# A change to a kernel

A Trainium2 kernel in raw Bass. Each change is traced through the code before it is run; then its result is given, and at the end why.

## The inputs

From the reference program:

~~~python
kernel_name = 'mk_adaln_d1_jaxref_r8_0e0a1a'
~~~

The reference program's inputs, by name, type and shape:

~~~text
L0_attn_hidden_states: float32 [32, 256, 128]
L0_attn_w_q: float32 [32, 128]
L0_attn_w_k: float32 [32, 128]
L0_attn_w_v: float32 [32, 128]
L0_attn_w_o: float32 [128, 32]
L0_attn_gate: float32 [1]
L0_attn_memory: float32 [32, 32]
L0_attn_memory_norm: float32 [32]
L0_ffn_w_gate: float32 [8, 128]
L0_ffn_W1: float32 [8, 128, 512]
L0_ffn_b1: float32 [8, 512]
L0_ffn_W2: float32 [8, 512, 128]
L0_ffn_b2: float32 [8, 128]
L0_c: float32 [32, 128]
L0_wmod: float32 [128, 768]
~~~

## The kernel

This version passes the check below. Parts that the changes do not touch are left out, as marked.

~~~python
import concourse.bass as bass
from concourse import mybir
from contextlib import ExitStack
import numpy as np
def build_adaln_block(nc, A):
    f32, f16 = mybir.dt.float32, mybir.dt.float16
    i32, u32 = mybir.dt.int32, mybir.dt.uint32
    ALU, ACT, AX = mybir.AluOpType, mybir.ActivationFunctionType, mybir.AxisListType
    ds = bass.ds
    BATCH, SEQ, D = 32, 256, 128
    DM = 32
    E, FF = 8, 512
    TOK = 128
    TILES = BATCH * SEQ // TOK
    PAIRS = BATCH // 2
    PT = 4
    W = D + 1
    LN_EPS, CLIP = 1e-5, 1e-6
    GPAIRS = (7, 5, 4)
    GROUPS = len(GPAIRS)
    PAIRS_TO = [sum(GPAIRS[:g + 1]) for g in range(GROUPS)]
    GT = tuple(n * PT for n in GPAIRS)
    G0 = tuple(PT * n - m for n, m in zip(PAIRS_TO, GT))
    GTM = max(GT)
    SLOT, SH = 2 * TOK, 2
    RING = 4
    ST = tuple(2 * TOK * n // SLOT + E - 1 for n in GT)
    S0 = tuple(sum(ST[:g]) for g in range(GROUPS + 1))
    SLOTS = S0[-1]
    LAG = 6
    BODY = 2 * RING
    TURNS = SLOTS // BODY
    JT = 2 * TOK * GTM // 2 // SLOT
    CH = 4
    CHUNKS = TILES // CH
    YRING = 8
    LN1 = (0, 2 * PT, 6 * PT, TILES)
    NORMS = [0] + [n // PT for n in LN1[1:-1]]
    EARLY = 2
    LOOPED = 4
    ZS = 8
    ZERO0 = tuple(sum(-(-s // ZS) for s in ST[:g]) for g in range(GROUPS + 1))
    MIX0 = S0[1] // BODY + 2
    MIXED = TURNS - MIX0
    KB = FF // 128
    ctx = ExitStack()
    with ctx:
        def sb(name, shape, dt):
            return ctx.enter_context(nc.sbuf_tensor(name, shape, dt))
        def pb(name, shape, dt):
            return ctx.enter_context(nc.psum_tensor(name, shape, dt))
        def sem(name):
            return ctx.enter_context(nc.semaphore(name))
        X = sb("X", [128, TILES * D], f32)
        GA = sb("GA", [128, BATCH * D], f32)
        ROW = sb("ROW", [128, TILES * 2 * D], f16)
# ... lines 57 to 69 left out
        mn2 = sb("mn2", [4 * DM, 1], f32)
        gate = sb("gate", [128, 1], f32)
        gate_terms = sb("gate_terms", [128, 8], f32)
        wvo = sb("wvo", [128, D], f32)
        memo = sb("memo", [4 * DM, D], f32)
        MEMO = sb("MEMO", [4 * DM, PAIRS, W], f32)
        MR = sb("MR", [4 * DM, 2, W], f32)
        wgT = sb("wgT", [128, E], f32)
        stats1 = sb("stats1", [128, TILES * 6], f32)
        mean1 = sb("mean1", [128, TILES], f32)
        rstd1 = sb("rstd1", [128, TILES], f32)
        shift1 = sb("shift1", [128, TILES], f32)
        ln1_scratch = sb("ln1_scratch", [128, 6 * TILES], f32)
        bound = sb("bound", [128, 8], f32)
        bound_all = sb("bound_all", [128, 8], f32)
        x_scales = sb("x_scales", [128, 12], f32)
        ATT = sb("ATT", [128, 8 * PT * D], f32)
        def attention(n, m=1):
            return ATT[:, n * PT * D:(n + m) * PT * D]
        XN, HT = (attention(n, 2).rearrange("p (b c) -> p b c", b=2) for n in (0, 2))
        T1, XN2, H2T = (attention(n) for n in (4, 6, 7))
        RL = sb("RL", [128, SEQ], f32)
        EX = sb("EX", [128, SEQ], f32)
        SIG = sb("SIG", [128, 2, SEQ], f32)
        KT = sb("KT", [128, 2, SEQ], f32)
        VP = sb("VP", [128, 2, PT, W], f32)
        AM = sb("AM", [128, 2, 3 * TOK], f32)
        DN = sb("DN", [128, 8], f32)
        RC = sb("RC", [128, 8], f32)
        stats2 = sb("stats2", [128, PT * 6], f32)
        meanvar2 = sb("meanvar2", [128, PT, 2], f32)
        rstd2 = sb("rstd2", [128, 3, PT], f32)
        HH = sb("HH", [128, PT * TOK], f16)
        HL = sb("HL", [128, PT * TOK], f16)
        identh = sb("identh", [128, 128], f16)
        wgh = sb("wgh", [128, 2 * E], f16)
        tiny = sb("tiny", [128, 1], f32)
        RT = sb("RT", [128, 12, GTM * E], f32)
        RS = sb("RS", [128, 12, GTM], f32)
        RC16 = sb("RC16", [128, GTM * E], f16)
        CW = sb("CW", [128, 2, TILES], f32)
        POS = sb("POS", [128, 2 * TILES], u32)
        EXPT = sb("EXPT", [128, SLOTS], i32)
        slot_ends = sb("slot_ends", [128, 3, E], f32)
        CMP = sb("CMP", [128, max(ST) * E], f32)
        iotaf = sb("iotaf", [128, 512], f32)
        iota_e = sb("iota_e", [128, GTM * E], f32)
        iota_j = sb("iota_j", [128, E * JT], f32)
        iota_s = sb("iota_s", [128, max(ST) * E], f32)
        notfirst = sb("notfirst", [128, E * TILES], f32)
        upper = sb("upper", [128, 128], f16)
        onesh = sb("onesh", [128, 128], f16)
        WST = sb("WST", [128, 2, E * FF], f32)
        W1S, W2S = (WST[:, n, :].bitcast(f16) for n in range(2))
        WT = sb("WT", [128, 2 * FF], f32)
        WP = WT[:].bitcast(f16).rearrange("p (i c) -> p i c", i=2)
        WCHUNKS = WST[:].rearrange("p n c -> p (n c)")
        YG = ROW[:].bitcast(f32)
        b1T = sb("b1T", [128, E * KB], f32)
        b2B = sb("b2B", [128, E * D], f32)
        w_parts = sb("w_parts", [128, 4], f32)
        w_bound = sb("w_bound", [128, 4], f32)
        w_bound_all = sb("w_bound_all", [128, 4], f32)
        f_scales = sb("f_scales", [128, 20], f32)
        zero = sb("zero", [128, 2 * D], f16)
        flag = sb("flag", [1, CHUNKS], f32)
        XT = WT[:].bitcast(f16).rearrange("p (r c) -> p r c", r=4)
        G = attention(0, 4).rearrange("p (r c) -> p r c", r=2)
        GH, GL = (attention(n, 2).bitcast(f16).rearrange("p (r c) -> p r c", r=2) for n in (4, 6))
        YR = VP[:].rearrange("p a b c -> p (a b c)")[:, 0:RING * SH * D].rearrange("p (r c) -> p r c", r=RING)
        psX = pb("psX", [128, 512], f32)
        psQK = pb("psQK", [128, 512], f32)
        psV = pb("psV", [128, 512], f32)
        psA = pb("psA", [128, 2048], f32)
        psS, psP = psA[:, 0:1024], psA[:, 1024:2048]
        psH = pb("psH", [128, 512], f32)
        psU = [[psA[:, 0:512], psA[:, 512:1024]], [psV[:], psH[:]]]
        psD = [psP[:, 0:512], psP[:, 512:1024]]
        xg = [nc.dram_tensor(f"slot_rows{g}", [ST[g] * SLOT, 2 * D], f16).ap() for g in range(GROUPS)]
        yg = [nc.dram_tensor(f"slot_out{g}", [ST[g] * SLOT, D], f32).ap() for g in range(GROUPS)]
        gsc = nc.dram_tensor("gate_rows", [BATCH, 2 * D], f32).ap()
        c_in, small_in, wmod_in, w_in = sem("c_in"), sem("small_in"), sem("wmod_in"), sem("w_in")
        x_in = [sem(f"x_in{n}") for n in range(8)]
        gr_out, ga_in, gb_in = sem("gr_out"), sem("ga_in"), sem("gb_in")
        ones_ready, const_ready, iota_done, route_const = sem("ones_ready"), sem("const_ready"), sem("iota_done"), sem("route_const")
        tiny_ready = sem("tiny_ready")
        zero_ready, zeroed = sem("zero_ready"), [sem(f"zeroed{g}") for g in range(GROUPS)]
        setup_link = sem("setup_link")
        c_exp, g_exp, silu_ready = sem("c_exp"), sem("g_exp"), sem("silu_ready")
        mod_mm, prep_mm, ga_mm, memo_ready, fold_ready = (sem("mod_mm"), sem("prep_mm"), sem("ga_mm"), sem("memo_ready"),
                                                            sem("fold_ready"))
        mod_ready, gr_ready, w_ready = sem("mod_ready"), sem("gr_ready"), sem("w_ready")
        ln1_var, ln1_ln, ln1_exp, ln1_ready = sem("ln1_var"), sem("ln1_ln"), sem("ln1_exp"), sem("ln1_ready")
        mr_in = [sem(f"mr_in{j}") for j in range(2)]
        bnd_ready, bnd_all, wb_ready, wb_all = sem("bnd_ready"), sem("bnd_all"), sem("wb_ready"), sem("wb_all")
        ws_ready, ws_high, ws_low, ws_moved = sem("ws_ready"), sem("ws_high"), sem("ws_low"), [sem(f"ws_moved{i}") for i in range(2)]
        xn_ready, xn_turned, hT_ready = sem("xn_ready"), sem("xn_turned"), sem("hT_ready")
        qk_done, rl_link, er_ready, sig_ready, kt_ready = (sem("qk_done"), sem("rl_link"), sem("er_ready"),
                                                           sem("sig_ready"), sem("kt_ready"))
        v_done, vp_ready, sc_done, av_done = sem("v_done"), sem("vp_ready"), sem("sc_done"), sem("av_done")
        am_ready, am_side, mem_done = sem("am_ready"), sem("am_side"), sem("mem_done")
        rc_link, rc_ready, t1_ready, t2_ready = sem("rc_link"), sem("rc_ready"), sem("t1_ready"), sem("t2_ready")
        var_ready, ln2_ln, ln2_exp, newton_link = (sem("var_ready"), sem("ln2_ln"),
                                                               sem("ln2_exp"), sem("newton_link"))
        xn2_ready, xn2_turned, h2t_ready = sem("xn2_ready"), sem("xn2_turned"), sem("h2t_ready")
        hi_ready, lo_ready, lg_done = sem("hi_ready"), sem("lo_ready"), sem("lg_done")
        parts_turned, row_ready = sem("parts_turned"), sem("row_ready")
        route_step, z_ready, ez_ready, choice_ready = sem("route_step"), sem("z_ready"), sem("ez_ready"), sem("choice_ready")
        rank_done, rbase_link, pos_ready = sem("rank_done"), sem("rbase_link"), sem("pos_ready")
        scattered = [sem(f"scattered{g}") for g in range(GROUPS)]
        xt_in = [sem(f"xt_in{k}") for k in range(RING)]
        y_out = [sem(f"y_out{k}") for k in range(RING)]
        up_done, g_ready = sem("up_done"), sem("g_ready")
        ghigh_ready, glow_ready, down_done, y_ready = sem("ghigh_ready"), sem("glow_ready"), sem("down_done"), sem("y_ready")
        gathered, scaled = [sem(f"gathered{n}") for n in range(2)], sem("scaled")
        half_in = [sem(f"half_in{h}") for h in range(2)]
        rows_in, mix_link, mixed, out_done = sem("rows_in"), sem("mix_link"), sem("mixed"), sem("out_done")
        block = ctx.enter_context(nc.Block())
        def ge(eng, s, v):
            if isinstance(v, int) and v <= 0:
                return
            eng.wait_ge(s, v)
        def links(eng, s, base):
            n = [0]
            def link(ins):
                n[0] += 1
                ins.then_inc(s, 1)
                eng.wait_ge(s, base + n[0])
            return link
        def steps(eng, step, route, after={}, weights=False, last=lambda: None, beside={}):
            for p in range(-1, 5):
                step(p, p % 2, p // 2, 0, **({"beside": beside[p]} if p in beside else {}))
                after.get(p, lambda: None)()
            for g, (first, end) in enumerate(((2, 4), (4, 6))):
                with eng.Fori(first, end) as n:
                    for k in range(2):
                        step(2 * n + 1 + k, 1 - k, n + k, g, **({"weights": (g, 2 * n - 4 + k)} if weights else {}))
                if g == 0:
                    route(g)
            for p in range(PAIRS - 3, PAIRS + 2):
                step(p, p % 2, p // 2, bisect(PAIRS_TO, p - 2))
                if p == PAIRS_TO[1] + 1:
                    route(1)
            last()
            route(GROUPS - 1)
        def ffn_loop(eng, stages, mix=None):
            offsets = [d for d, _, needs in stages if needs]
            held = [eng.alloc_register(f"expert{k}") for k in range(BODY)]
            free = max(2, -min(offsets))
            def fetch(n, lo):
                count = RING
                if isinstance(n, int):
                    count = min(count, SLOTS - BODY * n - lo)
                if count > 0:
                    eng.load(held[lo:lo + count], EXPT[0:1, ds(BODY * n + lo, count)])
            def turn(n, steps=BODY, mix=None):
                static = isinstance(n, int)
                for k in range(steps):
                    if k == free:
                        fetch(n, RING)
                    if k == RING + free:
                        fetch(n + 1, 0)
                    for d, run, needs in stages:
                        t, m = BODY * n + k + d, (k + d) // RING
                        if not static or 0 <= t < SLOTS:
                            run(t, (k + d) % RING, 2 * n + m,
                                eng.snap(held[(k + d) % BODY], min_val=0, max_val=E - 1) if needs else None)
                    if mix and k % 2:
                        mix(n - MIX0, n - MIX0, k // 2)
            fetch(0, 0)
            turn(0)
            if mix:
                with eng.Fori(1, MIX0) as n:
                    turn(n)
                with eng.Fori(MIX0, TURNS) as n:
                    turn(n, mix=mix)
            else:
                with eng.Fori(1, TURNS) as n:
                    turn(n)
            turn(TURNS, SLOTS - TURNS * BODY - min(d for d, _, _ in stages))
        def bisect(bounds, x):
            return sum(b <= x for b in bounds)
        def stored(k, slots):
            return len(range(k, slots, RING))
        def has(p):
            return not isinstance(p, int) or 0 <= p < PAIRS
        def product(kind, b, t, lo=0):
            o = (2 * kind + b) * 512 + t * W
            return psA[:, o + lo:o + W]
        LOCAL, MEMORY = 0, 1
        @block.sync
        def _(sp):
            sp.dma_start(cT[:], A["cT"]).then_inc(c_in, 16)
            sp.dma_start(wmod[:], A["wmod"]).then_inc(wmod_in, 16)
            xt = A["x"].rearrange("(t p) d -> p t d", p=128)
            Xv = X[:].rearrange("p (t d) -> p t d", d=D)
            sp.dma_start(Xv[:, 0:8, :], xt[:, 0:8, :]).then_inc(x_in[0], 16)
            for t, name in ((wqk, "wqkT"), (wv, "wv"), (woT, "woT"), (memT, "memT2"), (mn2, "mnorm2"), (gate, "gate"),
                            (wgT, "wgT")):
                sp.dma_start(t[:], A[name]).then_inc(small_in, 16)
            for n in range(1, 8):
                sp.dma_start(Xv[:, 8 * n:8 * n + 8, :], xt[:, 8 * n:8 * n + 8, :]).then_inc(x_in[n], 16)
            sp.wait_ge(gr_ready, 1)
            sp.dma_start(gsc, gate_pair[:, 0:2 * D]).then_inc(gr_out, 16)
            sp.wait_ge(gr_out, 16)
            sp.dma_start(GA[:, 2 * EARLY * D:].rearrange("p (b d) -> p b d", d=D),
                         gsc[2 * EARLY:, 0:D].rearrange("(o b) d -> o b d", o=1).broadcast_to([128, BATCH - 2 * EARLY, D])
                         ).then_inc(ga_in, 16)
            for n, name in enumerate(("W1", "W2")):
                sp.dma_start(WST[:, n, :].rearrange("p (k c) -> p k c", c=512), A[name].rearrange("p (k c) -> p k c", c=512)
                             ).then_inc(w_in, 16)
            sp.dma_start(b1T[:], A["b1T"]).then_inc(w_in, 16)
            sp.dma_start(b2B[:], A["b2"].rearrange("(o e) d -> o (e d)", o=1).broadcast_to([128, E * D])).then_inc(w_in, 16)
            xgu = [t.rearrange("(n p) d -> n p d", p=SLOT) for t in xg]
            ygu = [t.rearrange("(n t p) d -> n p t d", p=128, t=SH) for t in yg]
            def load(g, n, k):
                t = RING * n + k
                if isinstance(n, int):
                    g = bisect(S0, t) - 1
                    if t == S0[g]:
                        sp.wait_ge(scattered[g], 16 * 2 * GT[g])
                ge(sp, up_done, t - RING + 1)
                sp.dma_start_transpose(XT[:, k, :].rearrange("p (c r) -> p c r", c=2), xgu[g][t - S0[g]]).then_inc(xt_in[k], 16)
            def store(g, n, k):
                t = RING * n + k
                if isinstance(n, int):
                    g = bisect(S0, t) - 1
                sp.wait_ge(y_ready, t + 1)
                sp.dma_start(ygu[g][t - S0[g]], YR[:, k, :].rearrange("p (t d) -> p t d", t=SH)).then_inc(y_out[k], 16)
            def ring(n, g=None, h=None):
                for k in range(RING):
                    if not isinstance(n, int) or RING * n + k < SLOTS:
                        load(g, n, k)
                    if not isinstance(n, int) or LAG <= RING * n + k < SLOTS + LAG:
                        store(h, n + (k - LAG) // RING, (k - LAG) % RING)
            def move(c):
                if 0 <= c < 2 * E:
                    for i in range(2):
                        sp.wait_ge(ws_low, c + i + 1)
                        sp.dma_start(WCHUNKS[:, (c + i) * FF:(c + i + 1) * FF], WT[:, i * FF:(i + 1) * FF]).then_inc(ws_moved[i], 16)
            def clear(n):
                for g, a in enumerate(ZERO0[1:]):
                    if ZERO0[g] <= n < a:
                        s = (n - ZERO0[g]) * ZS
                        rows = xg[g][s * SLOT:min(s + ZS, ST[g]) * SLOT, :].rearrange("(t p) d -> p t d", p=128)
                        sp.dma_start(rows, zero[:].rearrange("p (o d) -> p o d", o=1).broadcast_to([128, rows.shape[1], 2 * D])
                                     ).then_inc(zeroed[g], 16)
            sp.wait_ge(zero_ready, 1)
            for p in range(LOOPED, PAIRS):
                sp.wait_ge(fold_ready, p - EARLY + 1)
                if p > LOOPED + 1:
                    sp.wait_ge(mem_done, p - 1)
                sp.dma_start(MR[:, p % 2, :], MEMO[:, p, :]).then_inc(mr_in[p % 2], 16)
                clear(p - LOOPED)
                move(2 * (p - LOOPED - 2))
            for i in range(2):
                sp.wait_ge(ws_moved[i], 16 * (E + 1))
            ring(0)
            sp.wait_ge(v_done, PAIRS)
            sp.dma_start(GA[:].rearrange("p (b d) -> p b d", d=D),
                         gsc[:, D:2 * D].rearrange("(o b) d -> o b d", o=1).broadcast_to([128, BATCH, D])).then_inc(gb_in, 16)
            ring(1)
            n = 2
            cuts = sorted(S0[1:] + tuple(s + LAG for s in S0[1:-1]))
            for cut in cuts:
                if cut // RING - n > 1:
                    with sp.Fori(n, cut // RING) as m:
                        ring(m, bisect(S0, RING * n) - 1, bisect(S0, RING * n - LAG) - 1)
                    n = cut // RING
                while n <= cut // RING:
                    ring(n)
                    n += 1
            while RING * n < SLOTS + LAG:
                ring(n)
                n += 1
            outv = A["out"].rearrange("(c t p) d -> c p t d", p=128, t=CH)
            with sp.Fori(0, CHUNKS - 1) as c:
                sp.wait_ge(mixed, c + 1)
                sp.dma_start(outv[c], X[:, ds(c * CH * D, CH * D)].rearrange("p (t d) -> p t d", d=D)).then_inc(out_done, 16)
            for h in range(2):
                sp.wait_ge(mixed, CHUNKS + h)
                first = (CHUNKS - 1) * CH + h * CH // 2
                sp.dma_start(outv[CHUNKS - 1][:, h * CH // 2:(h + 1) * CH // 2, :],
                             X[:, first * D:(first + CH // 2) * D].rearrange("p (t d) -> p t d", d=D)).then_inc(out_done, 16)
            sp.wait_ge(out_done, 16 * (CHUNKS + 1))
            for k in range(RING):
                sp.wait_ge(y_out[k], 16 * stored(k, SLOTS))
        @block.gpsimd
        def _(pool):
            nc.gpsimd.memset(ones[:], 1.0).then_inc(ones_ready, 1)
            nc.gpsimd.memset(ident[:], 0.0).then_inc(ones_ready, 1)
            nc.gpsimd.memset(mask[:], 1.0).then_inc(ones_ready, 1)
            pool.wait_ge(ones_ready, 3)
            nc.gpsimd.affine_select(out=ident[:], in_=ident[:], compare_op=ALU.not_equal, fill=1.0, base=0,
                                    pattern=[[-1, 128]], channel_multiplier=1).then_inc(const_ready, 1)
            nc.gpsimd.affine_select(out=mask[:], in_=mask[:], compare_op=ALU.is_ge, fill=0.0, base=0,
                                    pattern=[[1, TOK]], channel_multiplier=-1).then_inc(const_ready, 1)
            nc.gpsimd.memset(VP[:, :, :, 0:1], 1.0).then_inc(const_ready, 1)
            pool.wait_ge(const_ready, 3)
            nc.gpsimd.tensor_copy(identh[:], ident[:]).then_inc(const_ready, 1)
            nc.gpsimd.memset(tiny[:], LN_EPS).then_inc(tiny_ready, 1)
            nc.gpsimd.memset(zero[:], 0.0).then_inc(zero_ready, 1)
            for i in range(2):
                nc.gpsimd.memset(WP[:, i, 0:1], 0.0).then_inc(ws_moved[i], 16)
            nc.gpsimd.memset(onesh[:], 1.0).then_inc(iota_done, 1)
            nc.gpsimd.memset(upper[:], 0.0).then_inc(iota_done, 1)
            nc.gpsimd.memset(notfirst[:], 1.0).then_inc(iota_done, 1)
            io = iotaf[:].bitcast(i32)
            lists = ((iota_e, GTM * E, [[0, GTM], [1, E]], -E), (iota_j, E * JT, [[0, E], [SLOT, JT]], 0),
                     (iota_s, max(ST) * E, [[1, max(ST)], [0, E]], 0))
            for n, (t, size, pattern, low) in enumerate(lists):
                if n:
                    pool.wait_ge(iota_done, 3 + 2 * n)
                nc.gpsimd.iota(io[:, 0:size], pattern=pattern, base=low, channel_multiplier=0).then_inc(iota_done, 1)
                pool.wait_ge(iota_done, 4 + 2 * n)
                nc.gpsimd.tensor_copy(t[:], io[:, 0:size]).then_inc(iota_done, 1)
            nc.gpsimd.affine_select(out=upper[:], in_=upper[:], compare_op=ALU.is_gt, fill=-1.0, base=0,
                                    pattern=[[1, 128]], channel_multiplier=-1).then_inc(route_const, 1)
            for g in range(GROUPS):
                nf = notfirst[:, E * G0[g]:E * (G0[g] + GT[g])].rearrange("p (e t) -> p e t", t=GT[g])
                nc.gpsimd.affine_select(out=nf, in_=nf, compare_op=ALU.is_gt, fill=0.0, base=0,
                                        pattern=[[0, E], [1, GT[g]]], channel_multiplier=0).then_inc(route_const, 1)
            pool.wait_ge(bnd_ready, 1)
            nc.gpsimd.partition_all_reduce(bound_all[:, 0:3], bound[:, 0:3], 128, bass.bass_isa.ReduceOp.max).then_inc(bnd_all, 1)
            pool.wait_ge(bnd_all, 1)
            pool.wait_ge(ga_in, 16)
            pool.wait_ge(w_ready, 1)
            for p in range(EARLY, PAIRS):
                ge(pool, fold_ready, p - EARLY)
                for b in range(2):
                    h = slice(b * 64, b * 64 + DM)
                    nc.gpsimd.tensor_tensor(MEMO[h, p, 1:W], GA[h, (2 * p + b) * D:(2 * p + b + 1) * D], memo[h, :],
                                            ALU.mult).then_inc(memo_ready, 1)
                pool.wait_ge(memo_ready, 2 * (p - EARLY + 1))
                pair = GA[:, 2 * p * D:2 * (p + 1) * D].rearrange("p (b d) -> p b d", b=2)
                nc.gpsimd.tensor_tensor(pair, pair, wvo[:].rearrange("p (o d) -> p o d", o=1).broadcast_to([128, 2, D]),
                                        ALU.mult).then_inc(fold_ready, 1)
            pool.wait_ge(wb_ready, 1)
            nc.gpsimd.partition_all_reduce(w_bound_all[:, 0:3], w_bound[:, 0:3], 128, bass.bass_isa.ReduceOp.max).then_inc(wb_all, 1)
            def scatter(g):
                pool.wait_ge(zeroed[g], 16 * (ZERO0[g + 1] - ZERO0[g]))
                pool.wait_ge(pos_ready, g + 1)
                pool.wait_ge(row_ready, PAIRS_TO[g])
                for t in range(G0[g], G0[g] + GT[g]):
                    for k in range(2):
                        nc.gpsimd.indirect_dma_start(
                            xg[g], bass.IndirectOffsetOnAxis(ap=POS[:, k * TILES + t:k * TILES + t + 1], axis=0),
                            ROW[:, t * 2 * D:(t + 1) * 2 * D], None).then_inc(scattered[g], 16)
            def gather(c, g):
                if c >= YRING:
                    pool.wait_ge(mixed, c - YRING + 1)
                for n in range(2 * CH):
                    if c == CHUNKS - 1:
                        k, t = n // 2 % 2, n // 4 * 2 + n % 2
                        done = half_in[n // 4]
                    else:
                        k, t = n // CH, n % CH
                        done = gathered[c % 2]
                    o, i = ((c % YRING) * 2 * CH + k * CH + t) * D, k * TILES + c * CH + t
                    nc.gpsimd.indirect_dma_start(
                        YG[:, o:o + D], None, yg[g],
                        bass.IndirectOffsetOnAxis(ap=POS[:, i:i + 1], axis=0)).then_inc(done, 16)
                    if n == 2 and c:
                        landed(c - 1)
            def landed(c):
                pool.wait_ge(gathered[c % 2], 16 * 2 * CH * (c // 2 + 1))
                nc.gpsimd.memset(flag[:, c:c + 1], 0.0).then_inc(rows_in, 1)
            for g in range(GROUPS):
                scatter(g)
            for g in range(GROUPS):
                pool.wait_ge(scattered[g], 16 * 2 * GT[g])
            for g in range(GROUPS):
                for k in range(RING):
                    pool.wait_ge(y_out[k], 16 * stored(k, S0[g + 1]))
                for c in range(G0[g] // CH, (G0[g] + GT[g]) // CH):
                    gather(c, g)
        @block.scalar
        def _(act):
            nc.scalar.preload_act_table_set("natural_log_exp_and_others")
            act.wait_ge(c_in, 16)
            nc.scalar.activation(c_den[:], cT[:], ACT.Exp, scale=-1.0).then_inc(c_exp, 1)
            act.wait_ge(small_in, 16 * 7)
            nc.scalar.activation(gate_terms[:, 0:1], gate[:], ACT.Exp, scale=-1.0).then_inc(g_exp, 1)
            def weights_high(pair, n):
                c = 2 * pair
                for i in range(2):
                    ge(act, ws_moved[i], 16 * (pair + 1))
                    nc.scalar.activation(WP[:, i, 0:FF], WCHUNKS[:, ds((c + i) * FF, FF)], ACT.Copy,
                                         scale=f_scales[:, n:n + 1]).then_inc(ws_high, 1)
            def rows(s):
                ge(act, parts_turned, s + 1)
                nc.scalar.activation(ROW[:, ds(s * PT * 2 * D, PT * 2 * D)], psH[:].bitcast(f16), ACT.Copy).then_inc(row_ready, 1)
            def first_norm(n):
                a, b = LN1[n:n + 2]
                act.wait_ge(ln1_var, n + 1)
                nc.scalar.activation(ln1_scratch[:, a:b], ln1_scratch[:, 2 * TILES + a:2 * TILES + b], ACT.Ln).then_inc(ln1_ln, 1)
                act.wait_ge(ln1_ln, n + 1)
                nc.scalar.activation(rstd1[:, a:b], ln1_scratch[:, a:b], ACT.Exp, scale=-0.5).then_inc(ln1_exp, 1)
            first_norm(0)
            def step(p, j, half, g, weights=None):
                q, r = p - 1, p - 2
                if has(r):
                    if isinstance(r, int) and r == 0:
                        act.wait_ge(tiny_ready, 1)
                    ge(act, var_ready, r + 1)
                    nc.scalar.activation(rstd2[:, 1, :], meanvar2[:, :, 1], ACT.Ln, bias=tiny[:]).then_inc(ln2_ln, 1)
                    ge(act, ln2_ln, r + 1)
                    nc.scalar.activation(rstd2[:, 2, :], rstd2[:, 1, :], ACT.Exp, scale=-0.5).then_inc(ln2_exp, 1)
                if has(p - 3):
                    rows(p - 3)
                if has(p):
                    ge(act, qk_done, p + 1)
                    ge(act, sig_ready, p)
                    nc.scalar.activation(RL[:], psQK[:, 0:SEQ], ACT.Relu, scale=-1.0).then_inc(rl_link, 1)
                    ge(act, rl_link, p + 1)
                    nc.scalar.activation(EX[:], RL[:], ACT.Exp, scale=-1.0).then_inc(er_ready, 1)
                if has(q):
                    ge(act, am_ready, q + 1)
                    nc.scalar.activation(AM[:, :, TOK:SEQ], psS.rearrange("p (b c) -> p b c", b=2)[:, :, TOK:SEQ],
                                         ACT.Copy).then_inc(am_side, 1)
                if weights is not None:
                    act.wait_ge(ws_ready, 4)
                    weights_high(weights[1], weights[0])
                if has(r):
                    ge(act, xn2_turned, r + 1)
                    ge(act, lo_ready, r)
                    if isinstance(r, int) and r == 0:
                        act.wait_ge(bnd_all, 2)
                    for b in range(2):
                        last = nc.scalar.activation(
                            H2T[:, b * SEQ:(b + 1) * SEQ], psH[:, b * SEQ:(b + 1) * SEQ], ACT.Identity,
                            bias=modT[:, ds(3 * BATCH + 2 * r + b, 1)], scale=modT[:, ds(4 * BATCH + 2 * r + b, 1)])
                    last.then_inc(h2t_ready, 1)
                    ge(act, h2t_ready, r + 1)
                    ge(act, parts_turned, r)
                    nc.scalar.activation(HH[:], H2T[:], ACT.Copy).then_inc(hi_ready, 1)
                if has(p + 1):
                    if isinstance(p, int) and p + 1 in NORMS:
                        act.wait_ge(ln1_ready, NORMS.index(p + 1) + 1)
                    ge(act, xn_turned, p)
                    for t in range(PT):
                        last = nc.scalar.activation(XN[:, 1 - j, t * D:(t + 1) * D], X[:, ds((p + 1) * PT * D + t * D, D)],
                                                    ACT.Identity, bias=shift1[:, ds((p + 1) * PT + t, 1)],
                                                    scale=rstd1[:, ds((p + 1) * PT + t, 1)])
                    last.then_inc(xn_ready, 1)
                if has(p):
                    ge(act, sig_ready, p + 1)
                    for b in range(2):
                        last = nc.scalar.activation(KT[b * 64:b * 64 + DM, j, :], SIG[b * 64 + DM:b * 64 + 64, j, :],
                                                    ACT.Copy)
                    last.then_inc(kt_ready, 1)
                if has(p):
                    ge(act, v_done, p + 1)
                    ge(act, av_done, p - 1)
                    if isinstance(p, int) and p == 0:
                        act.wait_ge(const_ready, 4)
                    nc.scalar.activation(VP[:, j, :, 1:W], psV[:].rearrange("p (t d) -> p t d", d=D),
                                         ACT.Copy).then_inc(vp_ready, 1)
                if has(p + 1):
                    if isinstance(p, int) and p == -1:
                        act.wait_ge(mod_ready, 1)
                    ge(act, xn_turned, p + 2)
                    ge(act, v_done, p)
                    for b in range(2):
                        last = nc.scalar.activation(
                            HT[:, 1 - j, b * SEQ:(b + 1) * SEQ], psX[:, b * SEQ:(b + 1) * SEQ], ACT.Identity,
                            bias=modT[:, ds(2 * (p + 1) + b, 1)], scale=modT[:, ds(BATCH + 2 * (p + 1) + b, 1)])
                    last.then_inc(hT_ready, 1)
            def route(g):
                ge(act, z_ready, g + 1)
                nc.scalar.activation(RT[:, 1, :], RT[:, 0, :], ACT.Exp, scale=x_scales[:, 4:5]).then_inc(ez_ready, 1)
            def last_rows():
                rows(PAIRS - 1)
            steps(act, step, route, {0: lambda: first_norm(1), 2: lambda: first_norm(2), 4: lambda: act.wait_ge(ln1_ready, 3)},
                  weights=True, last=last_rows)
            def gelu(t, k, n, e):
                ge(act, up_done, t + 1)
                ge(act, glow_ready, t - 1)
                for m in range(KB):
                    last = nc.scalar.activation(G[:, k % 2, m * SLOT:(m + 1) * SLOT],
                                                psU[k % 2][m // 2][:, m % 2 * SLOT:(m % 2 + 1) * SLOT],
                                                ACT.Gelu, bias=b1T[:, ds(e * KB + m, 1)], scale=f_scales[:, 2:3])
                last.then_inc(g_ready, 1)
            act.wait_ge(pos_ready, 1)
            ffn_loop(act, ((0, gelu, True),))
            act.wait_ge(pos_ready, GROUPS)
            for first, last in ((MIXED, YRING), (YRING, CHUNKS - 1)):
                with act.Fori(first, last) as c:
                    ge(act, rows_in, c + 1)
                    for k in range(2):
                        for t in range(CH):
                            y = YG[:, ds((c - first // YRING * YRING) * 2 * CH * D + (k * CH + t) * D, D)]
                            done = nc.scalar.activation(y, y, ACT.Copy, scale=CW[:, k, ds(c * CH + t, 1)])
                    done.then_inc(scaled, 1)
        TOP, TINY = 2.0 ** 14, 2.0 ** -40
        def pow2(link, out, x):
            link(nc.vector.tensor_scalar(out.bitcast(i32), x.bitcast(i32), 0x7F800000, None, ALU.bitwise_and))
        @block.vector
        def _(dve):
# ... lines 569 to 575 left out
            def moments(link, sv, mean, d, v):
                link(nc.vector.tensor_tensor(mean, sv[:, 1, :], sv[:, 4, :], ALU.add))
                link(nc.vector.tensor_tensor(d, sv[:, 1, :], sv[:, 4, :], ALU.subtract))
                link(nc.vector.tensor_tensor(v, sv[:, 2, :], sv[:, 5, :], ALU.add))
                link(nc.vector.tensor_scalar(mean, mean, 0.5, None, ALU.mult))
                link(nc.vector.scalar_tensor_tensor(out=d, in0=d, scalar=0.25, in1=d, op0=ALU.mult, op1=ALU.mult))
                link(nc.vector.tensor_scalar(v, v, 1.0 / D, LN_EPS, ALU.mult, ALU.add))
                return nc.vector.tensor_tensor(v, v, d, ALU.add)
            def newton(link, y, v, a):
                link(nc.vector.scalar_tensor_tensor(out=a, in0=y, scalar=-0.5, in1=v, op0=ALU.mult, op1=ALU.mult))
                link(nc.vector.tensor_tensor(a, a, y, ALU.mult))
                return nc.vector.scalar_tensor_tensor(out=y, in0=a, scalar=1.5, in1=y, op0=ALU.add, op1=ALU.mult)
            def tiles(a, b):
                for t in range(a, b):
                    if t % 8 == 0:
                        dve.wait_ge(x_in[t // 8], 16)
                    last = nc.vector.bn_stats(stats1[:, t * 6:t * 6 + 6], X[:, t * D:t * D + D])
                return last
            def statistics(n, done=0):
                a, b = LN1[n:n + 2]
                link(tiles(max(a, done), b))
                sv = stats1[:, 6 * a:6 * b].rearrange("p (t k) -> p k t", k=6)
                moments(link, sv, mean1[:, a:b], m[1][:, a:b], m[2][:, a:b]).then_inc(ln1_var, 1)
            def refine(n):
                a, b = LN1[n:n + 2]
                dve.wait_ge(ln1_exp, n + 1)
                link(newton(link, rstd1[:, a:b], m[2][:, a:b], m[3][:, a:b]))
                nc.vector.scalar_tensor_tensor(out=shift1[:, a:b], in0=mean1[:, a:b], scalar=-1.0, in1=rstd1[:, a:b],
                                               op0=ALU.mult, op1=ALU.mult).then_inc(ln1_ready, 1)
# ... lines 605 to 642 left out
            def norm(out, x, mean, rstd):
                return nc.vector.tensor_scalar(out, x, mean, rstd, ALU.subtract, ALU.mult)
            def weights_low(c, n):
                for i in range(2):
                    ge(dve, ws_high, c + i + 1)
                    nc.vector.scalar_tensor_tensor(out=WP[:, i, FF:2 * FF], in0=WCHUNKS[:, ds((c + i) * FF, FF)],
                                                   scalar=f_scales[:, n:n + 1], in1=WP[:, i, 0:FF], op0=ALU.mult,
                                                   op1=ALU.subtract).then_inc(ws_low, 1)
# ... lines 651 to 653 left out
                def inverse(kind, n):
                    d, c = (t[:, 4 * kind:4 * kind + 4] for t in (DN, RC))
                    nc.vector.tensor_scalar(d.rearrange("p (k t) -> p k t", k=2), dens[:, 2 * kind:2 * kind + 2], CLIP, None,
                                            ALU.max).then_inc(rc_link, 1)
                    ge(dve, rc_link, n)
                    nc.vector.reciprocal(c, d).then_inc(rc_ready, 1)
                    ge(dve, rc_ready, n)
# ... lines 661 to 719 left out
            def route(g):
                link = route_link
                gt, first, n = GT[g], G0[g], GT[g] * E
                flat = lambda k: RT[:, k, 0:n]
                te = lambda k: flat(k).rearrange("p (t e) -> p t e", e=E)
# ... lines 725 to 731 left out
                dve.wait_ge(bnd_all, 2)
                dve.wait_ge(route_const, GROUPS + 1)
                less = iota_e[:, 0:n]
                link(nc.vector.tensor_reduce(row(0), lg, AX.X, ALU.max))
                tt(te(0), lg, wide(0), ALU.subtract).then_inc(z_ready, 1)
                ge(dve, z_ready, g + 1)
                def first_of(mask_):
                    link(nc.vector.tensor_reduce(row(5), te(5), AX.X, ALU.min))
                    link(tt(te(mask_), te(5), wide(5), ALU.is_equal))
# ... lines 741 to 791 left out
            def weight_bound(k, n, a, b):
                return nc.vector.tensor_reduce(w_parts[:, k:k + 1], WST[:, n, a:b], AX.X, ALU.max, apply_absolute_value=True)
            EDGE = E * FF // 4
            def first_bound():
                dve.wait_ge(w_in, 64)
                weight_bound(0, 0, 0, EDGE)
            def middle_bounds():
                weight_bound(1, 0, EDGE, E * FF)
                weight_bound(2, 1, 0, E * FF - EDGE)
            def last_bound():
                link(weight_bound(3, 1, E * FF - EDGE, E * FF))
                nc.vector.tensor_reduce(w_bound[:, 0:2], w_parts[:].rearrange("p (n k) -> p n k", k=2), AX.X, ALU.max)
                nc.vector.tensor_reduce(w_bound[:, 2:3], b1T[:], AX.X, ALU.max, apply_absolute_value=True).then_inc(wb_ready, 1)
# ... lines 805 to 818 left out
            SECOND_HALF, BESIDE = 40, 6
            def second_statistics():
                statistics(1)
                refine(1)
            def bounds_and_tiles():
                scales()
                tiles(LN1[2], SECOND_HALF)
            def last_refine():
                refine(2)
                middle_bounds()
            steps(dve, step, route, {0: second_statistics, 1: bounds_and_tiles, 2: lambda: statistics(2, SECOND_HALF + BESIDE), 3: last_refine, 4: weight_scales},
                  weights=True, beside={2: lambda: tiles(SECOND_HALF, SECOND_HALF + BESIDE), 3: first_bound, 4: last_bound})
            def split(t, k, n, e):
                ge(dve, g_ready, t + 1)
                ge(dve, down_done, t - 1)
                nc.vector.tensor_scalar(GH[:, k % 2, :], G[:, k % 2, :], f_scales[:, 3:4], None, ALU.mult).then_inc(ghigh_ready, 1)
                ge(dve, ghigh_ready, t + 1)
                nc.vector.scalar_tensor_tensor(out=GL[:, k % 2, :], in0=G[:, k % 2, :], scalar=f_scales[:, 3:4],
                                               in1=GH[:, k % 2, :], op0=ALU.mult, op1=ALU.subtract).then_inc(glow_ready, 1)
            def rows(t, k, n, e):
                ge(dve, down_done, t + 1)
                ge(dve, y_out[k], 16 * n)
                halves = lambda ap: ap.rearrange("p (h d) -> p h d", h=SH)
                bias = b2B[:, ds(e * D, D)].rearrange("p (o d) -> p o d", o=1).broadcast_to([128, SH, D])
                nc.vector.scalar_tensor_tensor(out=halves(YR[:, k, :]), in0=halves(psD[k % 2][:, 0:SH * D]),
                                               scalar=f_scales[:, 4:5], in1=bias, op0=ALU.mult, op1=ALU.add).then_inc(y_ready, 1)
            def mix(c, place, part, base=None, by_act=False):
                y = YG[:, ds(place * 2 * CH * D, 2 * CH * D)].rearrange("p (k t d) -> p k t d", k=2, t=CH)
                if part == 0:
                    dve.wait_ge(gb_in, 16)
                    ge(dve, rows_in, c + 1)
                    cw = CW[:, :, ds(c * CH, CH)].rearrange("p k (t o) -> p k t o", o=1).broadcast_to([128, 2, CH, D])
                    nc.vector.tensor_tensor(y, y, cw, ALU.mult).then_inc(mix_link, 1)
                    return
                if part == 1 and by_act:
                    ge(dve, scaled, c - MIXED + 1)
                else:
                    ge(dve, mix_link, (3 * c if base is None else base) + part)
                if part == 1:
                    nc.vector.tensor_tensor(y[:, 0], y[:, 0], y[:, 1], ALU.add).then_inc(mix_link, 1)
                elif part == 2:
                    yb = y[:, 0].rearrange("p (b t) d -> p b t d", t=2)
                    gb = GA[:, ds(c * CH // 2 * D, CH // 2 * D)].rearrange("p (b o d) -> p b o d", o=1, d=D)\
                        .broadcast_to([128, CH // 2, 2, D])
                    nc.vector.tensor_tensor(yb, yb, gb, ALU.mult).then_inc(mix_link, 1)
                else:
                    x = X[:, ds(c * CH * D, CH * D)].rearrange("p (t d) -> p t d", d=D)
                    nc.vector.tensor_tensor(x, x, y[:, 0], ALU.add).then_inc(mixed, 1)
            dve.wait_ge(pos_ready, GROUPS)
            ffn_loop(dve, ((-3, rows, True), (-1, split, False)), mix)
            for first, last in ((MIXED, YRING), (YRING, CHUNKS - 1)):
# ... lines 870 to 872 left out
            def mix_half(h, base):
                c, t = CHUNKS - 1, CH // 2
                first = c * CH + h * t
                y = YG[:, (c - YRING) * 2 * CH * D:(c - YRING + 1) * 2 * CH * D].rearrange(
                    "p (k h t d) -> p k h t d", k=2, h=2, t=t)[:, :, h]
                dve.wait_ge(half_in[h], 16 * CH)
                cw = CW[:, :, first:first + t].rearrange("p k (t o) -> p k t o", o=1).broadcast_to([128, 2, t, D])
                nc.vector.tensor_tensor(y, y, cw, ALU.mult).then_inc(mix_link, 1)
# ... lines 881 to 891 left out
        def _(pe):
# ... lines 893 to 906 left out
            def first_gates():
                pe.wait_ge(gr_ready, 1)
                for b in range(2 * EARLY):
                    last = mm(psH[:, b * D:(b + 1) * D], ident[0:BATCH, b:b + 1].broadcast_to([BATCH, 128]), gate_pair[:, 0:D],
                              start=True, stop=True)
                last.then_inc(ga_mm, 1)
            def step(p, j, half, g):
# ... lines 914 to 975 left out
                if has(p):
# ... lines 977 to 985 left out
                    if not isinstance(p, int) or p >= LOOPED:
                        pe.wait_ge(mr_in[j], 16 * (half - LOOPED // 2 + 1))
                    elif p >= EARLY:
                        pe.wait_ge(memo_ready, 2 * (p - EARLY + 1))
                    for b in range(2):
# ... lines 991 to 994 left out
            def route(g):
                pe.wait_ge(route_const, GROUPS + 1)
                pe.wait_ge(choice_ready, g + 1)
                pe.wait_ge(vp_ready, min(PAIRS, PAIRS_TO[g] + 2))
                pe.wait_ge(row_ready, PAIRS_TO[g])
                n = GT[g] * E
                mm(psV[:, 0:n], upper[:], RC16[:, 0:n], start=True, stop=True)
                mm(psH[:, 0:n].rearrange("p (e t) -> p e t", e=E), onesh[:], RC16[:, 0:n].rearrange("p (t e) -> p e t", e=E),
                   start=True, stop=True).then_inc(rank_done, 1)
                pe.wait_ge(rbase_link, g + 1)
            steps(pe, step, route, {-1: first_gates})
            def up(t, k, n, e):
                ge(pe, xt_in[k], 16 * (n + 1))
                ge(pe, g_ready, t - 1)
                for m in range(KB):
                    o = psU[k % 2][m // 2][:, m % 2 * SLOT:(m % 2 + 1) * SLOT]
                    for c, (a, b) in enumerate(((0, 0), (0, 1), (1, 0))):
                        last = mm(o, W1S[:, ds(e * 2 * FF + a * FF + m * 128, 128)], XT[:, k, b * SLOT:(b + 1) * SLOT],
                                  start=(c == 0), stop=(c == 2))
                last.then_inc(up_done, 1)
            def down(t, k, n, e):
                ge(pe, glow_ready, t + 1)
                ge(pe, y_ready, t - 1)
                for h in range(SH):
                    for m in range(KB):
                        i = m * SLOT + h * TOK
                        for c, (a, b) in enumerate(((GH, 0), (GH, 1), (GL, 0))):
                            last = mm(psD[k % 2][:, h * D:(h + 1) * D], a[:, k % 2, i:i + TOK],
                                      W2S[:, ds(e * 2 * FF + b * FF + m * D, D)],
                                      start=(m == 0 and c == 0), stop=(m == KB - 1 and c == 2))
                last.then_inc(down_done, 1)
# ... lines 1026 to 1031 left out
def kernel(**inputs):
# ... lines 1033 to 1051 left out
    A = {k: nc.dram_tensor("in_" + k, v.shape, mybir.dt.float32, kind="ExternalInput").ap() for k, v in arrays.items()}
    A["out"] = nc.dram_tensor("out", (8192, 128), mybir.dt.float32, kind="ExternalOutput").ap()
# ... lines 1054 to 1057 left out
~~~

## The check

Each version is built for the chip and then run in the instruction-level simulator with its race detector on. The run must end, and the outputs must be finite and agree with the reference within bounds. A version can fail by a data race, a semaphore race, a deadlock, NaN or inf, wrong values, a read of memory that it has not written, or a refusal by the build. The simulator fills memory that was never written with NaN and refuses most reads of bytes that still belong to an earlier tile. The race detector takes semaphore waits and drains, with what follows from them, as order. Queue order serves between TensorE's matmuls and transposes, except in the row-tile case below; on another engine it does not order a compute instruction's write after an earlier compute instruction's read, whatever the distance. It also counts as data races, when nothing orders them, two engines on one PSUM bank and 32-partition quadrant, reads included; two matmuls from different row tiles of one tiling mode into one bank and quadrant; and two Pool instructions in which different Q7 cores both read or both write the same 16 partitions, the cores being counted from each operand's start partition. A wait on an engine's compute instruction covers its earlier compute instructions. Most reads of SBUF or PSUM bytes last written under another tensor's name are refused, padding included.

## Change 1, to the kernel above

~~~diff
--- before.py
+++ after.py
@@ -176,12 +176,12 @@
         parts_turned, row_ready = sem("parts_turned"), sem("row_ready")
         route_step, z_ready, ez_ready, choice_ready = sem("route_step"), sem("z_ready"), sem("ez_ready"), sem("choice_ready")
         rank_done, rbase_link, pos_ready = sem("rank_done"), sem("rbase_link"), sem("pos_ready")
-        scattered = [sem(f"scattered{g}") for g in range(GROUPS)]
+        scattered = [[sem(f"scattered{g}_{k}") for k in range(2)] for g in range(GROUPS)]
         xt_in = [sem(f"xt_in{k}") for k in range(RING)]
         y_out = [sem(f"y_out{k}") for k in range(RING)]
         up_done, g_ready = sem("up_done"), sem("g_ready")
         ghigh_ready, glow_ready, down_done, y_ready = sem("ghigh_ready"), sem("glow_ready"), sem("down_done"), sem("y_ready")
-        gathered, scaled = [sem(f"gathered{n}") for n in range(2)], sem("scaled")
+        gathered, scaled = [[sem(f"gathered{n}_{k}") for k in range(2)] for n in range(2)], sem("scaled")
         half_in = [sem(f"half_in{h}") for h in range(2)]
         rows_in, mix_link, mixed, out_done = sem("rows_in"), sem("mix_link"), sem("mixed"), sem("out_done")
         block = ctx.enter_context(nc.Block())
@@ -287,7 +287,8 @@
                 if isinstance(n, int):
                     g = bisect(S0, t) - 1
                     if t == S0[g]:
-                        sp.wait_ge(scattered[g], 16 * 2 * GT[g])
+                        for j in range(2):
+                            sp.wait_ge(scattered[g][j], 16 * GT[g])
                 ge(sp, up_done, t - RING + 1)
                 sp.dma_start_transpose(XT[:, k, :].rearrange("p (c r) -> p c r", c=2), xgu[g][t - S0[g]]).then_inc(xt_in[k], 16)
             def store(g, n, k):
@@ -412,9 +413,10 @@
                 pool.wait_ge(row_ready, PAIRS_TO[g])
                 for t in range(G0[g], G0[g] + GT[g]):
                     for k in range(2):
+                        ge(pool, scattered[g][k], 16 * (t - G0[g]))
                         nc.gpsimd.indirect_dma_start(
                             xg[g], bass.IndirectOffsetOnAxis(ap=POS[:, k * TILES + t:k * TILES + t + 1], axis=0),
-                            ROW[:, t * 2 * D:(t + 1) * 2 * D], None).then_inc(scattered[g], 16)
+                            ROW[:, t * 2 * D:(t + 1) * 2 * D], None).then_inc(scattered[g][k], 16)
             def gather(c, g):
                 if c >= YRING:
                     pool.wait_ge(mixed, c - YRING + 1)
@@ -424,7 +426,12 @@
                         done = half_in[n // 4]
                     else:
                         k, t = n // CH, n % CH
-                        done = gathered[c % 2]
+                        done = gathered[c % 2][n % 2]
+                    if g < GROUPS - 1:
+                        if n > 1:
+                            pool.wait_ge(done, 16 * (CH * (c // 2) + n // 2))
+                        elif c:
+                            pool.wait_ge(gathered[(c - 1) % 2][n % 2], 16 * CH * ((c - 1) // 2 + 1))
                     o, i = ((c % YRING) * 2 * CH + k * CH + t) * D, k * TILES + c * CH + t
                     nc.gpsimd.indirect_dma_start(
                         YG[:, o:o + D], None, yg[g],
@@ -432,12 +439,14 @@
                     if n == 2 and c:
                         landed(c - 1)
             def landed(c):
-                pool.wait_ge(gathered[c % 2], 16 * 2 * CH * (c // 2 + 1))
+                for k in range(2):
+                    pool.wait_ge(gathered[c % 2][k], 16 * CH * (c // 2 + 1))
                 nc.gpsimd.memset(flag[:, c:c + 1], 0.0).then_inc(rows_in, 1)
             for g in range(GROUPS):
                 scatter(g)
             for g in range(GROUPS):
-                pool.wait_ge(scattered[g], 16 * 2 * GT[g])
+                for k in range(2):
+                    pool.wait_ge(scattered[g][k], 16 * GT[g])
             for g in range(GROUPS):
                 for k in range(RING):
                     pool.wait_ge(y_out[k], 16 * stored(k, S0[g + 1]))
~~~

### Trace

1. The diff, hunk by hunk.
 - Declarations: `scattered` becomes 3x2 semaphores and `gathered` 2x2, five more in all.
 - SP `load`: the single wait of `16 * 2 * GT[g]` becomes two waits of `16 * GT[g]`.
 - Pool `scatter`: a new `ge(pool, scattered[g][k], 16 * (t - G0[g]))` before each indirect DMA, which now increments `scattered[g][k]`.
 - Pool `gather`: `done = gathered[c % 2][n % 2]`, with new waits when `g < GROUPS - 1`.
 - Pool `landed`: two waits of `16 * CH * (c // 2 + 1)`.
 - Pool, between the scatters and gathers: two waits per group.
 No buffer, bank, shape or address changes.

2. Constants. `GPAIRS = (7, 5, 4)` gives `GT = (28, 20, 16)`, `PAIRS_TO = [7, 12, 16]` and `G0 = (0, 28, 48)`. With `CH = 4`, `CHUNKS = 16`. Group 0 gathers chunks 0 to 6, group 1 chunks 7 to 11, group 2 chunks 12 to 15.

3. Is there room for the semaphores? Adding up the printed `sem(...)` declarations gives about 115 before, so about 120 after. The Trainium skill's overview page gives 256 hardware semaphores per NeuronCore. Some of those are reserved, but a margin remains.

4. Scatter counts. For g=0, t=0: the value is 0, and `ge` returns on `v <= 0`, so k=0 and k=1 issue at once. At t=1, k=0 waits `scattered[0][0] >= 16`, which only the t=0, k=0 DMA can supply. At t=14 the wait is 224, with 14 DMAs issued on that semaphore. At t=27 it is 432 with 27 issued; the final value is 448 = 16*28. For g=1, t=28 gives 0 again on fresh semaphores `scattered[1][*]`, and t=47 gives 16*19=304 after 19 issues. For g=2, t=63 gives 240 after 15. Each wait equals everything issued so far on that semaphore, so no later increment can stand in for an earlier one.

5. Can the scatter waits hang? Each waits for a DMA issued earlier by the same queue, whose own conditions (`zeroed`, `pos_ready`, `row_ready`) are waited for before the loop. The DMA needs nothing later from Pool. It completes.

6. Does SP still see both halves? `load` at `t == S0[g]` loops `for j in range(2)` and waits 16*GT[g] on each: 448, 320, 256, the exact totals. Using `j` leaves the slot parameter `k` untouched for `XT[:, k, :]`. The `isinstance(n, int)` guard requires the turn holding S0[g] to be static. `cuts` contains S0[1:]; the Fori covers n up to `cut // RING` exclusive, and the `while n <= cut // RING` runs the cut's turn in Python. First slot loads are therefore preceded by both waits.

7. Does the reuse of ROW as YG stay protected? `YG = ROW[:].bitcast(f32)`, so gathers overwrite scatter sources. Before the first gather Pool waits `scattered[g][k], 16 * GT[g]` for all three g and both k, hence all 128 scatter DMAs. The reads of ROW have landed before any gather writes.

8. Gather counts, chunk 0. n=0 and n=1: neither `n > 1` nor `c` holds, so no wait. n=2 waits `gathered[0][0] >= 16*(0+1)`, from n=0. n=3 waits `gathered[0][1] >= 16`, from n=1. n=7 waits 48 on parity 1, after n=1,3,5. Each parity semaphore ends at 64.

9. Chunk 1. n=0 waits `gathered[0][0] >= 16*4*(0+1) = 64`, chunk 0's full count; n=1 likewise for parity 1. n=2 waits `gathered[1][0] >= 16`, then issues, then `landed(0)` waits both at 64. Chunk 2, n=2: `16*(4*1+1) = 80` on `gathered[0][0]`: four from chunk 0 plus n=0 of chunk 2. Correct.

10. Middle trip, chunk 7 (g=1). n=0 waits `gathered[0][0] >= 16*4*(3+1) = 256`: even chunks 0,2,4,6 give 16 increments of 16, which is 256. n=6 waits `gathered[1][0] >= 16*(4*3+3) = 240`: chunks 1,3,5 give 12 and n=0,2,4 give 3. `landed(6)` at n=2 waits 256 on both. Chunk 11, n=7: 16*(20+3)=368; issued before it on parity 1 are 20+3. All are reachable by DMAs already issued.

11. The unguarded group 2: does mixing several in flight on one semaphore allow an early pass? The Trainium skill's DMA page warns that two DMAs sharing a semaphore can satisfy a wait meant for one. Chunk 12 sends four DMAs on each `gathered[0][*]`; the first wait on them is `landed(12)` in chunk 13, of 16*4*(6+1)=448, the total of seven even chunks. Chunk 14 is the next user of `gathered[0]` and issues only after that wait. `landed(11)` in chunk 12 waits 384 on `gathered[1][*]`, total of six odd chunks, while only `gathered[0]` is being raised. `landed(13)` waits 448 and `landed(14)` 512 during chunk 15, whose DMAs go to `half_in`. No partial count is waited for.

12. Does the last chunk use a wrong kind of `done`? For c=15, `done = half_in[n // 4]` is a single semaphore, four DMAs each. Chunk 15 lies in g=2, so the new branch using `done` is skipped. The printed `half_in` wait of `16 * CH` = 64 matches four DMAs.

13. Could the extra waits close a cycle with the vector engine? From c=8 Pool waits `mixed >= c-7`. Mixing chunk 0 needs `rows_in >= 1`, raised by `landed(0)` in chunk 1. The new waits in `gather` concern only previously issued gather DMAs, whose inputs (`y_out`, POS) were settled first. The position of `landed` inside chunk n=2 and of the y_out waits is unchanged, so no edge from Pool to another engine is added or moved later in program order.

14. Consumers of rows. DVE and ACT wait on `rows_in`, raised by the memset after both gathered waits. `landed`'s loop variable is local and cannot disturb `k` in `gather`. Slot reuse in YG still stands behind `mixed`. In the left-out parts of mix_half and `kernel` no use of these names can be judged; none is printed.

15. Weighing. The riskiest access is the read of YG rows after `rows_in`, now resting on two semaphores; `landed` waits both full counts. The slot loads rest on the two waits in `load`. Every new intermediate wait equals the exact total issued, and every reduced total is matched by its pair. The forecast is that the version passes, with more waiting on Pool.

Verdict before the run: it passes the check (chance of passing: 95 in 100).

### Result

The version passed the check. It also gave the right result on a Trainium2 chip.

## Why change 1 passed

A near version failed with a semaphore race:

~~~text
SemaphoreRace: Pool (I-724) waits for semaphore $189 scattered0 >= 16, which can be met by Pool (I-718) (incremented it to 16) and also by Pool (I-721) (incremented it to 32): on hardware the wait may pass after either.
~~~

From that version to this one:

~~~diff
--- before.py
+++ after.py
@@ -177,10 +177,10 @@
         route_step, z_ready, ez_ready, choice_ready = sem("route_step"), sem("z_ready"), sem("ez_ready"), sem("choice_ready")
         rank_done, rbase_link, pos_ready = sem("rank_done"), sem("rbase_link"), sem("pos_ready")
-        scattered = [sem(f"scattered{g}") for g in range(GROUPS)]
+        scattered = [[sem(f"scattered{g}_{k}") for k in range(2)] for g in range(GROUPS)]
         xt_in = [sem(f"xt_in{k}") for k in range(RING)]
         y_out = [sem(f"y_out{k}") for k in range(RING)]
         up_done, g_ready = sem("up_done"), sem("g_ready")
         ghigh_ready, glow_ready, down_done, y_ready = sem("ghigh_ready"), sem("glow_ready"), sem("down_done"), sem("y_ready")
-        gathered, scaled = [sem(f"gathered{n}") for n in range(2)], sem("scaled")
+        gathered, scaled = [[sem(f"gathered{n}_{k}") for k in range(2)] for n in range(2)], sem("scaled")
         half_in = [sem(f"half_in{h}") for h in range(2)]
         rows_in, mix_link, mixed, out_done = sem("rows_in"), sem("mix_link"), sem("mixed"), sem("out_done")
@@ -288,5 +288,6 @@
                     g = bisect(S0, t) - 1
                     if t == S0[g]:
-                        sp.wait_ge(scattered[g], 16 * 2 * GT[g])
+                        for j in range(2):
+                            sp.wait_ge(scattered[g][j], 16 * GT[g])
                 ge(sp, up_done, t - RING + 1)
                 sp.dma_start_transpose(XT[:, k, :].rearrange("p (c r) -> p c r", c=2), xgu[g][t - S0[g]]).then_inc(xt_in[k], 16)
@@ -413,8 +414,8 @@
                 for t in range(G0[g], G0[g] + GT[g]):
                     for k in range(2):
-                        ge(pool, scattered[g], 16 * (2 * (t - G0[g]) + k - 1))
+                        ge(pool, scattered[g][k], 16 * (t - G0[g]))
                         nc.gpsimd.indirect_dma_start(
                             xg[g], bass.IndirectOffsetOnAxis(ap=POS[:, k * TILES + t:k * TILES + t + 1], axis=0),
-                            ROW[:, t * 2 * D:(t + 1) * 2 * D], None).then_inc(scattered[g], 16)
+                            ROW[:, t * 2 * D:(t + 1) * 2 * D], None).then_inc(scattered[g][k], 16)
             def gather(c, g):
                 if c >= YRING:
@@ -426,10 +427,10 @@
                     else:
                         k, t = n // CH, n % CH
-                        done = gathered[c % 2]
+                        done = gathered[c % 2][n % 2]
                     if g < GROUPS - 1:
                         if n > 1:
-                            pool.wait_ge(gathered[c % 2], 16 * (2 * CH * (c // 2) + n - 1))
+                            pool.wait_ge(done, 16 * (CH * (c // 2) + n // 2))
                         elif c:
-                            pool.wait_ge(gathered[(c - 1) % 2], 16 * (2 * CH * ((c - 1) // 2 + 1) + n - 1))
+                            pool.wait_ge(gathered[(c - 1) % 2][n % 2], 16 * CH * ((c - 1) // 2 + 1))
                     o, i = ((c % YRING) * 2 * CH + k * CH + t) * D, k * TILES + c * CH + t
                     nc.gpsimd.indirect_dma_start(
@@ -439,10 +440,12 @@
                         landed(c - 1)
             def landed(c):
-                pool.wait_ge(gathered[c % 2], 16 * 2 * CH * (c // 2 + 1))
+                for k in range(2):
+                    pool.wait_ge(gathered[c % 2][k], 16 * CH * (c // 2 + 1))
                 nc.gpsimd.memset(flag[:, c:c + 1], 0.0).then_inc(rows_in, 1)
             for g in range(GROUPS):
                 scatter(g)
             for g in range(GROUPS):
-                pool.wait_ge(scattered[g], 16 * 2 * GT[g])
+                for k in range(2):
+                    pool.wait_ge(scattered[g][k], 16 * GT[g])
             for g in range(GROUPS):
                 for k in range(RING):
~~~

The place where this could most easily break is a wait for one DMA while a second DMA is in flight on the same semaphore. The near version had that. `ge(pool, scattered[g], 16 * (2 * (t - G0[g]) + k - 1))` first waits at t=1, k=0, for 16, when the k=0 and k=1 DMAs of t=0 are both issued and unwaited. The message says the wait "can be met by Pool (I-718)" and "also by Pool (I-721)"; these are likely those two DMAs.

Here `ge(pool, scattered[g][k], 16 * (t - G0[g]))` with `.then_inc(scattered[g][k], 16)` waits for everything issued so far on its own semaphore: 16 at t=1 after one DMA, 432 at t=27 after 27. Two DMAs may still be in flight, but on different semaphores.

Gather follows the same scheme for groups 0 and 1: `done = gathered[c % 2][n % 2]` and `16 * (CH * (c // 2) + n // 2)`. Group 2 has no intermediate waits, and `landed` waits for full totals.

The rule comes from the message. The Trainium skill's DMA page agrees: the engines' increments of two DMAs in flight can together fill one count, and each in-flight slot needs its own semaphore.

The trace in hindsight. The forecast was right. Step 4 decided it for scatter, steps 8 to 10 for gather: each wait equals the total already issued on its semaphore. Step 11 closed the unguarded group 2.

Step 13 holds as worded, since it speaks of program order: `rows_in` for chunk c-1 is still raised after n=2 of chunk c. In time the signal can come later, because for c from 1 to 11 that DMA now first waits `16 * (CH * (c // 2) + n // 2)`. No cycle follows, since that wait needs only an issued DMA.

The other counts recomputed hold: 448, 320, 256 for scatter; 80, 240, 368 for gather; 384, 448, 512 in `landed`. The result settles the doubt about hangs. Step 14 left the hidden lines open.

To carry over. When waits are added to limit the DMAs in flight, check that each wait value equals the full total issued so far on that semaphore, or that every increment it leaves out is ordered after those it counts. Where one of two is waited for while the other stays in flight, that takes a semaphore for each, and whatever needs both must then stand behind both DMAs.
